# A change to a kernel

A Trainium2 kernel in raw Bass. Each change is traced through the code before it is run; then its result is given, and at the end why.

## The inputs

From the reference program:

~~~python
kernel_name = 'mk_gnn_resnorm_d2_gnn_r8_e627a1'
~~~

The reference program's inputs, by name, type and shape:

~~~text
x: float32 [6250, 64]
src: int32 [206250]
dst: int32 [206250]
edge_attr_64: float32 [206250, 64]
edge_type_4: int32 [206250]
L0_gnn_W1_w: float32 [64, 64]
L0_gnn_W1_b: float32 [64]
L0_gnn_W2_w: float32 [64, 64]
L0_gnn_W2_b: float32 [64]
L0_gnn_W_att_w: float32 [64, 64]
L0_gnn_W_att_b: float32 [64]
L0_gnn_a: float32 [128, 1]
L1_gnn_W_fc: float32 [64, 64]
L1_gnn_W_fcr: float32 [64, 64]
L1_gnn_loop_W: float32 [64, 64]
~~~

## The kernel

This version passes the check below. Parts that the changes do not touch are left out, as marked.

~~~python
import concourse.bass as bass
from concourse import mybir
from contextlib import ExitStack
P = 128
D = 64
N = 6250
E = 206250
TPC = 4
CH = TPC * P
NCH = -(-E // (2 * CH))
HT = NCH * TPC
HALF = HT * P
T = 2 * HT
SPC = 2 * TPC
NT = -(-N // P)
NPAD = NT * P
ACCW = NPAD + P
GT = 7
NG = NT // GT
XW = D + 2
BIG = float(2.0 ** 100)
NW = 32
META = 12
UNROLL = 4
HEAD = 2 * UNROLL
BLK = -(-T // P)
def lagged(m, u, lag):
    d = u - lag
    return m * UNROLL + d, d % 4, m + d // 4, d % 2, m * 2 + d // 2
def live(m, k):
    return not isinstance(m, int) or 0 <= k < NCH
def late(m, count):
    return not isinstance(m, int) or count > 0
def run_steps(eng, lags, step):
    total = NCH + lags
    loops = (NCH - HEAD) // UNROLL
    for s in range(HEAD):
        step(s // UNROLL, s % UNROLL)
    with eng.Fori(HEAD // UNROLL, HEAD // UNROLL + loops) as m:
        for u in range(UNROLL):
            step(m, u)
    for s in range(HEAD + loops * UNROLL, total):
        step(s // UNROLL, s % UNROLL)
def edge_loads(m, k):
    if not isinstance(m, int):
        return 2
    left = min(max(E - HALF - k * CH, 0), CH)
    return 1 + (left >= P) + (left % P > 0)
def whole_slots(m, k):
    return [s for s in range(SPC) if s % 2 == 0 or not isinstance(m, int) or HALF + k * CH + s // 2 * P < E]
assert HEAD + (NCH - HEAD) // UNROLL * UNROLL <= (E - HALF) // CH
class Chain:
    def __init__(self, eng, sem, base=0):
        self.eng, self.sem, self.base, self.n = eng, sem, base, 0
    def __call__(self, ins):
        ins.then_inc(self.sem, 1)
        self.n += 1
        self.eng.wait_ge(self.sem, self.base + self.n)
def gnn_kernel(nc, x, src, dst, edge_attr, edge_type, W1, b1, W2, b2, Watt, batt, a, Wfc, Wfcr, loopW, out):
    f32, i32, u32, bf16 = mybir.dt.float32, mybir.dt.int32, mybir.dt.uint32, mybir.dt.bfloat16
    ALU, ACT, AX = mybir.AluOpType, mybir.ActivationFunctionType, mybir.AxisListType
    ds = bass.ds
    xtab = nc.dram_tensor("xtab", (NPAD, XW), f32).ap()
    htab = nc.dram_tensor("htab", (NPAD, D), f32).ap()
    negd = nc.dram_tensor("negd", (2 * HALF,), bf16).ap()
    ctx = ExitStack()
    with ctx:
        def sb(name, shape, dt=f32):
            return ctx.enter_context(nc.sbuf_tensor(name, shape, dt))
        def sem(name):
            return ctx.enter_context(nc.semaphore(name))
# ... lines 72 to 74 left out
        relC = sb("relC", [P, T])
        meta = sb("meta", [1, NCH * META], i32)
        bnd = sb("bnd", [P, NCH])
        acc = [sb("accA", [P, ACCW]), sb("accB", [P, ACCW])]
        xs = sb("xs", [P, NT, D])
# ... lines 80 to 82 left out
        xtb = hh[:, :, :].rearrange("p a b -> p (a b)")[:, 0:NT * XW].rearrange("p (t c) -> p t c", c=XW)
        ident = sb("ident", [P, P])
# ... lines 85 to 87 left out
        ones = sb("ones", [1, P])
        W1b = sb("W1b", [D + 1, D + 1])
        W2b = sb("W2b", [D + 1, D])
        WH = sb("WH", [D, P])
        loopS = sb("loopS", [D, D])
        BD = sb("BD", [P, P])
        vdst = sb("vdst", [D, P])
        wl = sb("wl", [D, 5 * D + D + 1 + 2])
        wW1, wW2, wWfc = (wl[:, i * D:(i + 1) * D] for i in range(3))
        wWfcr = wl[:, 3 * D:5 * D]
        wAtt = wl[:, 5 * D:6 * D + 1]
        wa = wl[:, 6 * D + 1:6 * D + 3]
# ... lines 100 to 102 left out
        NF = 10752
        arena = sb("arena", [P, NF])
        at = [0]
        def carve(n, dt=f32):
            w = n if dt in (f32, i32, u32) else -(-n // 2)
            ap = arena[:, at[0]:at[0] + w]
            at[0] += w
            assert at[0] <= NF
            return ap if dt == f32 else ap.bitcast(dt)
# ... lines 112 to 117 left out
        neg = [sb(f"neg{i}", [P, CH + 1], bf16) for i in range(2)]
        F = [carve(CH) for _ in range(2)]
        M = [carve(CH) for _ in range(2)]
# ... lines 121 to 138 left out
        prodT = sb("prodT", [D + 1, GT * P])
        x1T = sb("x1T", [D, GT * P])
        big = sb("big", [P, ACCW])
        sdst = big
        at1 = [0]
        def carve1(n):
            ap = big[:, at1[0]:at1[0] + n]
            at1[0] += n
            assert at1[0] <= ACCW
            return ap
# ... lines 149 to 152 left out
        Y = carve1(CH)
        V = [carve1(SPC * P).rearrange("p (s c) -> p s c", c=P) for _ in range(2)]
# ... lines 155 to 157 left out
        drow = carve(HT * 2 + 1, i32)
        negs = carve(HT * 2, bf16)
        rows_dst = carve(BLK * P, i32).rearrange("p (b j) -> p b j", j=P)
        rowf = carve(BLK * P).rearrange("p (b j) -> p b j", j=P)
        dT = carve(T)
        rows_src = hh[:, :, :].rearrange("p a b -> p (a b)")[:, NT * XW:NT * XW + BLK * P].bitcast(i32).rearrange(
            "p (b j) -> p b j", j=P)
        XG = 25
        xv = arena[:, 0:XG * D].rearrange("p (t c) -> p t c", c=D)
        sums_ = sb("sums_", [P, NT])
        vsrc = sb("vsrc", [P, D + 2])
        ps = ctx.enter_context(nc.psum_tensor("ps", [P, 8 * 512], f32))
        def bank(i, a=0, b=512):
            return ps[:, i * 512 + a:i * 512 + b]
        s_const = sem("const_ready")
        s_clear = sem("totals_cleared")
        s_w = sem("weights_loaded")
        s_watt = sem("attention_weights_loaded")
        s_vsp = sem("vsrc_product")
        s_x = sem("x_loaded")
        s_drow = sem("dst_flat_loaded")
        s_pads = sem("pads_set")
        s_rsrc = sem("src_rows_loaded")
# ... lines 181 to 183 left out
        s_rowT = sem("rows_transposed")
        s_srcT = sem("src_table")
        s_dT = sem("dst_transposed_out")
        s_bcu = sem("bases_used")
        s_tab = sem("tables_ready")
        s_xpart = sem("x_in_table")
        s_xones = sem("ones_in_table")
        s_xv = sem("x_times_v")
        s_negs = sem("flags_ready")
        s_negd = sem("flags_stored")
        s_cont = sem("cont_loaded")
        s_bc = sem("bases_broadcast")
        s_wT = sem("weights_transposed")
        s_wS = sem("weights_ready")
        s_xT = sem("x_transposed")
        s_xTs = sem("xT_ready")
        s_sd = sem("sdst_product")
        s_sds = sem("sdst_ready")
        s_xtb = sem("xtab_built")
        s_xtd = sem("xtab_stored")
        s_dve = sem("dve_chain")
# ... lines 205 to 233 left out
        s_val = sem("values_ready")
        s_out = sem("out_stored")
        NCONST = 14
        XQ = -(-NPAD // 512)
        s_apart = sem("apart")
        def apart(eng):
            eng.sem_inc(s_apart, 1)
        block = ctx.enter_context(nc.Block())
        def v3(t):
            return t.rearrange("p (t c) -> p t c", c=D)
        def chunk_meta(eng, k, count):
            _, got = nc.values_load_multi_w_load_instructions(
                meta[0:1, ds(k * META, count)], engines=[eng.engine], min_val=0, max_val=N,
                skip_runtime_bounds_check_because="dst values, N for padding, or a difference of two")
            return got
        def table(t, k, step=1):
            return t[:, ds(k * SPC, SPC)]
        @block.sync
        def _(sp):
            def tiles_of(rows_, arr, done):
                whole = E // P // P * P
                nb, rest = whole // P, E // P - whole
                sp.dma_start(rows_[:, 0:nb, :], arr[0:whole * P].rearrange("(b q j) -> q b j", q=P, j=P)).then_inc(done, 16)
                sp.dma_start(rows_[0:rest, nb, :],
                             arr[whole * P:(whole + rest) * P].rearrange("(q j) -> q j", j=P)).then_inc(done, 16)
                sp.dma_start(rows_[rest:rest + 1, nb, 0:E % P],
                             arr[(whole + rest) * P:E].rearrange("(q j) -> q j", q=1)).then_inc(done, 16)
            for view, w in ((wAtt[:, 0:D], Watt), (wa[:, 0:1], a[0:D, :]), (wa[:, 1:2], a[D:2 * D, :]),
                            (wAtt[:, D:D + 1], batt.rearrange("(o i) -> o i", i=1))):
                sp.dma_start(view, w).then_inc(s_watt, 16)
            sp.wait_ge(s_const, 2)
            full = (NT - 1) * P
            sp.dma_start(xs[:, 0:NT - 1, :], x[0:full, :].rearrange("(t p) c -> p t c", p=P)).then_inc(s_x, 16)
            sp.dma_start(xs[0:N - full, NT - 1, :], x[full:N, :]).then_inc(s_x, 16)
            tiles_of(rows_src, src, s_rsrc)
            sp.wait_ge(s_const, 3)
            tiles_of(rows_dst, dst, s_rdst)
            sp.wait_ge(s_const, 5)
            EP = T
            full = E // EP
            for lo, hi in ((0, full // 16 * 16), (full // 16 * 16, full)):
                sp.dma_start(drow[lo:hi, 1:EP + 1],
                             dst[lo * EP:hi * EP].rearrange("(p e) -> p e", e=EP)).then_inc(s_drow, 16)
            sp.dma_start(drow[full:full + 1, 1:E - full * EP + 1],
                         dst[full * EP:E].rearrange("(p e) -> p e", p=1)).then_inc(s_drow, 16)
            last = dst[0:(P - 1) * EP].rearrange("(p e) -> p e", e=EP)[:, EP - 1:EP]
            with nc.allow_non_contiguous_dma(reason="one element per partition"):
                sp.dma_start(drow[1:113, 0:1], last[0:112, :]).then_inc(s_drow, 16)
                sp.dma_start(drow[113:P, 0:1], last[112:P - 1, :]).then_inc(s_drow, 16)
            sp.wait_ge(s_pads, 1)
            tiles_of(rows_src, edge_type, s_rtype)
            sp.wait_ge(s_xones, 1)
            for i, lo in enumerate(range(0, NT, XG)):
                hi = min(lo + XG, NT)
                sp.wait_ge(s_xpart, 1 + i)
                sp.wait_ge(s_xtb, 1 + i)
                sp.dma_start(xtab[lo * P:hi * P, :].rearrange("(t p) c -> p t c", p=P), xtb[:, lo:hi, :]).then_inc(s_xtd, 16)
            sp.wait_ge(s_negs, 1)
            sp.dma_start(negd.rearrange("(p e) -> p e", p=P), negs).then_inc(s_negd, 16)
            sp.wait_ge(s_negd, 16)
            sp.dma_start(cont[:, :], negd[HALF:HALF + 1].rearrange("(a b) -> a b", b=1).to_broadcast([P, 1])).then_inc(s_cont, 16)
            def load_flags(L, m, u):
                k, _, _, s2, n2 = lagged(m, u, 0)
                if live(m, k):
                    if late(m, n2):
                        sp.wait_ge(L["max_done"], k - 1)
                    for h in range(2):
                        part = negd[ds(h * HALF + k * CH, CH)].rearrange("(a e) -> a e", a=1)
                        sp.dma_start(neg[s2][h * D:(h + 1) * D, 0:CH], part.to_broadcast([D, CH])).then_inc(L[f"neg_loaded_{s2}"], 16)
# ... lines 303 to 324 left out
            for g in range(NG):
                sp.wait_ge(layers[1]["rows_done"], g + 1)
                full = min(GT, (N - g * GT * P) // P)
                sp.dma_start(out[g * GT * P:(g * GT + full) * P, :].rearrange("(t p) c -> p t c", p=P),
                             hs[:, g * GT:g * GT + full, :]).then_inc(s_out, 16)
            rest = N % P
            sp.dma_start(out[N - rest:N, :], hs[0:rest, NT - 1, :]).then_inc(s_out, 16)
            sp.wait_ge(s_out, 16 * (NG + 1))
        @block.gpsimd
        def _(g):
            g.memset(xs[:, NT - 1, :], 0.0).then_inc(s_const, 1)
            g.memset(rows_src[:, BLK - 1, :], 0).then_inc(s_const, 1)
            g.memset(rows_dst[:, BLK - 1, :], N).then_inc(s_const, 1)
            g.memset(drow, N).then_inc(s_const, 1)
            g.wait_ge(s_const, 4)
            g.memset(drow[0:1, 0:1], -1).then_inc(s_const, 1)
            g.memset(ident[:, :], 0.0).then_inc(s_const, 1)
            g.wait_ge(s_const, 6)
            g.affine_select(out=ident[:, :], in_=ident[:, :], compare_op=ALU.not_equal, fill=1.0,
                            base=0, pattern=[[-1, P]], channel_multiplier=1).then_inc(s_const, 1)
            g.iota(iota_i[:, :], pattern=[[1, P]], base=0, channel_multiplier=0).then_inc(s_const, 1)
            for t, value in ((ones[:, :], 1.0), (BD[:, :], 0.0), (bndM[:, :], -BIG), (neg[0][:, CH:CH + 1], 0.0),
                             (neg[1][:, CH:CH + 1], 0.0), (W1b[:, :], 0.0)):
                g.memset(t, value).then_inc(s_const, 1)
            g.memset(xtb[:, :, D:D + 1], 1.0).then_inc(s_xones, 1)
            g.memset(acc[1][:, :], 0.0).then_inc(s_clear, 1)
            def gather(L, tab, zz, m, u):
                k, s4, n4, _, _ = lagged(m, u, 0)
                if not live(m, k):
                    return
                g.wait_ge(L["ix_ready"], k + 1)
                if late(m, n4):
                    g.wait_ge(L["sum_done"] if zz is z0 else s_y, k - 3)
                apart(g)
                for s in whole_slots(m, k):
                    w = XW if zz is z0 else D
                    g.indirect_dma_start(zz[s4][:, s, 0:w], None, tab[:, :],
                                         bass.IndirectOffsetOnAxis(ap=ixb[s4][:, s:s + 1], axis=0)
                                         ).then_inc(L[f"z_loaded_{s4}"], 16)
            g.wait_ge(s_xtd, 32)
            run_steps(g, 0, lambda m, u: gather(layers[0], xtab, z0, m, u))
            def merge(L, t, rows_):
                if t < NG:
                    if t >= 2:
                        g.wait_ge(L["n_product"], t - 1)
                    cols = slice(t * GT * P, (t + 1) * GT * P)
                    g.tensor_tensor(merged[t % 2][0:rows_, :], acc[0][0:rows_, cols], acc[1][0:rows_, cols], ALU.add).then_inc(L["merged"], 1)
            L = layers[0]
            g.wait_ge(L["join_done"], 1)
            merge(L, 0, D + 1)
            merge(L, 1, D + 1)
            for t in range(NG):
                g.wait_ge(L["xn_ready"], t + 1)
                if t >= 2:
                    g.wait_ge(L["centred"], t - 1)
                g.tensor_tensor(v3(summed[t % 2]), v3(share[t % 2]), xs[:, t * GT:(t + 1) * GT, :], ALU.add).then_inc(L["sum_ready"], 1)
                merge(L, t + 2, D + 1)
            g.wait_ge(L["merged"], NG)
            g.memset(acc[1][:, :], 0.0).then_inc(L["rows_done"], 1)
            g.wait_ge(L["h_stored"], 16 * NG)
            run_steps(g, 0, lambda m, u: gather(layers[1], htab, z1, m, u))
            g.wait_ge(layers[1]["join_done"], 1)
            for t in range(NG):
                merge(layers[1], t, P)
        @block.scalar
        def _(act):
            chain = Chain(act, s_act)
            for view, w in ((wW1, W1), (wW2, W2), (wWfc, Wfc), (wWfcr[:, 0:D], Wfcr), (wWfcr[:, D:2 * D], Wfcr),
                            (loopS[:, :], loopW), (W2b[D:D + 1, :], b2.rearrange("(i o) -> i o", i=1))):
                act.dma_start(view, w).then_inc(s_w, 16)
            act.wait_ge(s_const, NCONST)
            act.dma_start(W1b[D:D + 1, 0:D], b1.rearrange("(i o) -> i o", i=1)).then_inc(s_w, 16)
            act.wait_ge(s_x, 32)
            for lo in range(0, NT, XG):
                hi = min(lo + XG, NT)
                act.activation(xtb[:, lo:hi, 0:D], xs[:, lo:hi, :], ACT.Copy).then_inc(s_xpart, 1)
            act.wait_ge(s_srcT, 1)
            for k in range(4):
                act.activation(ixb[k][:, :], table(srcT, k), ACT.Copy).then_inc(layers[0]["ix_ready"], 1)
            for q in range(XQ):
                w = min(512, NPAD - q * 512)
                act.wait_ge(s_xT, q + 1)
                act.activation(big[0:D, q * 512:q * 512 + w], bank(4 + q % 2, 0, w)[0:D, :], ACT.Copy).then_inc(s_xTs, 1)
            for q in range(XQ):
                w = min(512, NPAD - q * 512)
                act.wait_ge(s_sd, q + 1)
                act.activation(sdst[:, q * 512:q * 512 + w], bank(4 + q % 2, 0, w), ACT.Identity, bias=vsrc[:, D + 1:D + 2],
                               scale=0.125).then_inc(s_sds, 1)
            def copy_params(L, m, u):
                k, s4, n4, _, _ = lagged(m, u, 0)
                if live(m, k):
                    if late(m, n4):
                        act.wait_ge(L[f"z_loaded_{s4}"], n4 * (16 * SPC))
                        act.wait_ge(L["onehot_ready"], (k - 3) * SPC)
                    if L is layers[1] or late(m, n4):
                        act.activation(ixb[s4][:, :], table(srcT, k), ACT.Copy).then_inc(L["ix_ready"], 1)
                    act.activation(relb[s4][:, :], table(relT, k), ACT.Copy).then_inc(L["rel_ready"], 1)
                    act.activation(relc[s4][:, :], table(relC, k), ACT.Copy).then_inc(L["rel_ready"], 1)
            def exp_fac(L, m, u, lag):
                k, _, _, s2, n2 = lagged(m, u, lag)
                if live(m, k):
                    act.wait_ge(L["fac_product"], k + 1)
                    if late(m, n2):
                        act.wait_ge(L["acc_done"], (k - 1) * SPC)
                    act.activation(fac[:, 2 * s2:2 * s2 + 2], bank(7, 0, 2), ACT.Exp,
                                   scale=-1.0).then_inc(L["fac_ready"], 1)
            def step0(m, u):
                L = layers[0]
# ... lines 433 to 450 left out
            def join_exp(L):
                act.wait_ge(L["join_ready"], 1)
                act.activation(join[:, 6:8], join[:, 4:6], ACT.Exp).then_inc(L["join_exp"], 1)
            def square_and_root(L, t):
                act.wait_ge(L["centred"], t + 1)
                if t >= 2:
                    act.wait_ge(L["var_ready"], t - 1)
                act.activation(square[t % 2], ybuf[t % 2], ACT.Square).then_inc(L["squared"], 1)
                act.wait_ge(L["var_ready"], t + 1)
                act.activation(small[t % 2][:, 4 * GT:5 * GT], small[t % 2][:, 3 * GT:4 * GT], ACT.Sqrt).then_inc(L["std_ready"], 1)
            L = layers[0]
# ... lines 462 to 481 left out
            def step1(m, u):
                L = layers[1]
# ... lines 484 to 504 left out
            L = layers[1]
# ... lines 506 to 509 left out
        def _(pe):
            pe.wait_ge(s_const, NCONST)
            def rows_transposed(n):
                pe.wait_ge(s_rowf, n)
                for b in range(BLK):
                    q = min(P, T - b * P)
                    last = pe.transpose(ps[:, b * P:b * P + q], rowf[0:q, b, :], ident[0:q, 0:q])
                last.then_inc(s_rowT, 1)
            pe.wait_ge(s_watt, 16 * 4)
            pe.matmul(bank(7, 0, D + 1), wa[:, 0:1].to_broadcast([D, P]), wAtt, start=True, stop=True)
            pe.matmul(bank(7, D + 1, D + 2), wa[:, 1:2].to_broadcast([D, P]), wAtt[:, D:D + 1], start=True, stop=True).then_inc(s_vsp, 1)
            rows_transposed(1)
            pe.wait_ge(s_w, 16 * 8)
            for i, w in enumerate((wW1, wW2, wWfc)):
                pe.transpose(bank(6, i * D, (i + 1) * D)[0:D, :], w, ident[0:D, 0:D])
            pe.transpose(bank(6, 3 * D, 4 * D), wWfcr, ident[0:D, 0:D])
            pe.matmul(bank(6, 4 * D, 4 * D + 1)[0:D, :], wAtt[:, 0:D], wa[:, 1:2], start=True, stop=True)
            pe.matmul(bank(6, 5 * D, 6 * D)[0:D, :], wWfc, loopS[:, :], start=True, stop=True).then_inc(s_wT, 1)
            pe.wait_ge(s_x, 32)
            for q in range(XQ):
                if q >= 2:
                    pe.wait_ge(s_xTs, q - 1)
                for t in range(4 * q, min(4 * q + 4, NT)):
                    last = pe.transpose(bank(4 + q % 2, (t % 4) * P, (t % 4 + 1) * P)[0:D, :], xs[:, t, :], ident[:, :])
                last.then_inc(s_xT, 1)
            def sdst_products(lo, hi):
                for q in range(lo, hi):
                    w = min(512, NPAD - q * 512)
                    if q >= 2:
                        pe.wait_ge(s_sds, q - 1)
                    pe.matmul(bank(4 + q % 2, 0, w), vdst[:, :], big[0:D, q * 512:q * 512 + w],
                              start=True, stop=True).then_inc(s_sd, 1)
            def bases(h):
                for b in range(0, HT, 512):
                    w = min(512, HT - b)
                    last = pe.matmul(ps[:, 6 * 512 + b:6 * 512 + b + w], ones[0:1, :], dT[0:1, h * HT + b:h * HT + b + w],
                                     start=True, stop=True)
                last.then_inc(s_bc, 1)
            pe.wait_ge(s_srcT, 1)
            rows_transposed(2)
            pe.wait_ge(s_wS, 1)
            pe.wait_ge(s_xTs, XQ)
            sdst_products(0, 2)
            pe.wait_ge(s_dT, 1)
            bases(0)
            sdst_products(2, 4)
            rows_transposed(3)
            pe.wait_ge(s_bcu, 1)
            bases(1)
            sdst_products(4, XQ)
            def fac_products(L, m, u, lag):
                k, _, _, s2, n2 = lagged(m, u, lag)
                if live(m, k):
                    pe.wait_ge(L["drop_ready"], k + 1)
                    if late(m, k):
                        pe.wait_ge(L["fac_ready"], k)
                    for h in range(2):
                        last = pe.matmul(bank(7, h, h + 1), pick[:, h, :], drop[:, s2:s2 + 1], start=True, stop=True)
                    last.then_inc(L["fac_product"], 1)
# ... lines 569 to 587 left out
            def step0(m, u):
                L = layers[0]
# ... lines 590 to 606 left out
                    last.then_inc(s_mt, 1)
                fac_products(L, m, u, 2)
            pe.wait_ge(s_tab, 1)
            pe.wait_ge(s_sds, XQ)
            run_steps(pe, 3, step0)
            def join_products(L):
                pe.wait_ge(L["bnd_done"], NCH)
                pe.wait_ge(L["fac_ready"], NCH)
                pe.matmul(bank(7, 100, 101), pick[:, 0, :], F[(NCH - 1) % 2][:, CH - 1:CH], start=True, stop=True)
                pe.matmul(bank(7, 101, 102), pick[:, 1, :], bndM[:, (NCH - 1) % 2:(NCH - 1) % 2 + 1], start=True, stop=True).then_inc(L["join_product"], 1)
            L = layers[0]
            join_products(L)
            def n_products(t):
                pe.wait_ge(L["merged"], t + 1)
                if t >= 2:
                    pe.wait_ge(L["xn_ready"], t - 1)
                for i in range(GT):
                    last = pe.matmul(bank(t % 2, i * (D + 1), (i + 1) * (D + 1)), merged[t % 2][0:D + 1, i * P:(i + 1) * P], W1b[:, :],
                                     start=True, stop=True)
                last.then_inc(L["n_product"], 1)
# ... lines 627 to 656 left out
            def step1(m, u):
                L = layers[1]
# ... lines 659 to 694 left out
            L = layers[1]
# ... lines 696 to 703 left out
        @block.vector
        def _(dve):
            chain = Chain(dve, s_dve)
            dve.memset(acc[0][:, :], 0.0)
            dve.memset(prodT[D:D + 1, :], 1.0)
            dve.wait_ge(s_const, NCONST)
            dve.tensor_copy(iota[:, :], iota_i[:, :])
            for h in range(2):
                dve.tensor_copy(pick[:, h, :].rearrange("p (a c) -> p a c", a=2),
                                ident[:, h * D:(h + 1) * D].unsqueeze(1).to_broadcast([P, 2, D]))
            metas = meta[:, :].rearrange("p (k n) -> p k n", n=META)
            def halves(t):
                return [t.rearrange("p (t h) -> p h t", h=2)[:, h, :] for h in range(2)]
            dve.wait_ge(s_vsp, 1)
            dve.tensor_copy(vsrc[:, 0:D], bank(7, 0, D))
            chain(dve.tensor_scalar(vsrc[:, D:D + 2], bank(7, D, D + 2), 0.125, None, ALU.mult))
            dve.wait_ge(s_x, 32)
            for t in range(0, NT, XG):
                n = min(XG, NT - t)
                chain(dve.tensor_tensor(xv[:, 0:n, :], xs[:, t:t + n, :], vsrc[:, 0:D].unsqueeze(1).to_broadcast([P, n, D]), ALU.mult))
                chain(dve.tensor_reduce(sums_[:, t:t + n], xv[:, 0:n, :], AX.X, ALU.add))
                dve.tensor_scalar(xtb[:, t:t + n, D + 1], sums_[:, t:t + n], 0.125, vsrc[:, D:D + 1],
                                  ALU.mult, ALU.add).then_inc(s_xtb, 1)
            dve.wait_ge(s_rsrc, 48)
            chain(dve.tensor_copy(rowf, rows_src))
            dve.sem_inc(s_rowf, 1)
            dve.memset(rows_src[:, BLK - 1, :], 1).then_inc(s_pads, 1)
            dve.wait_ge(s_rowT, 1)
            for h in range(2):
                last = dve.tensor_copy(halves(srcT)[h], ps[:, h * HT:(h + 1) * HT])
            chain(last)
# ... lines 735 to 739 left out
            dve.tensor_copy(WH[:, 0:D], bank(6, 2 * D, 3 * D)[0:D, :])
            dve.tensor_copy(WH[:, D:P], bank(6, 5 * D, 6 * D)[0:D, :])
            dve.tensor_copy(BD[0:D, 0:D], bank(6, 3 * D, 4 * D)[0:D, :])
            dve.tensor_copy(BD[D:P, D:P], bank(6, 3 * D, 4 * D)[D:P, :])
            chain(dve.tensor_copy(vdst[:, :], bank(6, 4 * D, 4 * D + 1)[0:D, :].to_broadcast([D, P])))
            dve.sem_inc(s_wS, 1)
            dve.wait_ge(s_rdst, 48)
            dve.wait_ge(s_rowT, 1)
            chain(dve.tensor_copy(rowf, rows_dst))
            dve.sem_inc(s_rowf, 1)
            dve.wait_ge(s_rowT, 2)
            chain(dve.tensor_copy(dT, ps[:, 0:T]))
            dve.sem_inc(s_dT, 1)
            dve.wait_ge(s_rtype, 48)
            chain(dve.tensor_copy(rowf, rows_src))
            dve.sem_inc(s_rowf, 1)
            for h in range(2):
                dve.wait_ge(s_bc, h + 1)
                base = ps[:, 6 * 512:6 * 512 + HT]
                dve.tensor_tensor(halves(relT)[h], dT[:, h * HT:(h + 1) * HT], base, ALU.subtract)
                chain(dve.tensor_tensor(halves(relC)[h].rearrange("p (k i) -> p k i", i=TPC),
                                        dT[:, h * HT:(h + 1) * HT].rearrange("p (k i) -> p k i", i=TPC),
                                        base[:, ::TPC].unsqueeze(2).to_broadcast([P, NCH, TPC]), ALU.subtract))
                if h == 1:
                    chain(dve.tensor_copy(join[:, 0:1], base[:, 0:1]))
                    chain(dve.tensor_scalar(bnd[:, :], base[:, ::TPC], join[:, 0:1], -BIG, ALU.not_equal, ALU.mult))
                dve.sem_inc(s_bcu, 1)
                row = dT[0:1, h * HT:(h + 1) * HT].rearrange("p (k i) -> p k i", i=TPC)
                dve.tensor_copy(metas[:, :, 1:1 + SPC].rearrange("p k (i h) -> p h k i", h=2)[:, h, :, :], row)
                nxt = dT[0:1, (h + 1) * HT - (NCH - 1) * TPC:(h + 1) * HT:TPC] if h else dT[0:1, TPC:HT + 1:TPC]
# ... lines 770 to 774 left out
            for h in range(2):
                last = dve.tensor_scalar(halves(biasT)[h], ps[:, h * HT:(h + 1) * HT], 0.0, 0.625, ALU.is_equal, ALU.mult)
            chain(last)
            dve.wait_ge(s_drow, 16 * 5)
            rf = rowf.rearrange("p b j -> p (b j)")[:, 0:T]
            chain(dve.tensor_tensor(rf, drow[:, 1:T + 1], drow[:, 0:T], ALU.not_equal))
            chain(dve.tensor_scalar(negs, rf, -BIG, None, ALU.mult))
            dve.sem_inc(s_negs, 1)
            dve.wait_ge(s_sds, XQ)
            chain(dve.memset(sdst[:, NPAD:ACCW], 0.0))
            dve.wait_ge(s_clear, 1)
            dve.wait_ge(s_negd, 16)
            dve.sem_inc(s_tab, 1)
            dve.wait_ge(s_cont, 16)
# ... lines 789 to 835 left out
            def step0(m, u):
                L = layers[0]
# ... lines 838 to 901 left out
            def join_halves(L, rows_, chain):
                dve.wait_ge(L["join_product"], 1)
                dve.wait_ge(L["acc_done"], NCH * SPC)
                chain(dve.tensor_copy(join[:, 0:2], bank(7, 100, 102)))
                chain(dve.tensor_tensor(join[:, 2:3], join[:, 0:1], cont[:, 0:1], ALU.add))
                chain(dve.tensor_tensor(join[:, 3:4], join[:, 2:3], join[:, 1:2], ALU.max))
                chain(dve.tensor_tensor(join[:, 4:5], join[:, 2:3], join[:, 3:4], ALU.subtract))
                chain(dve.tensor_tensor(join[:, 5:6], join[:, 1:2], join[:, 3:4], ALU.subtract))
                dve.sem_inc(L["join_ready"], 1)
                dve.wait_ge(L["join_exp"], 1)
                apart(dve)
                at_ = chunk_meta(dve, 0, 3)[2:]
                for h in range(2):
                    one = acc[h][0:rows_, ds(at_[0], 1)]
                    chain(dve.tensor_scalar(one, one, join[0:rows_, 6 + h:7 + h], None, ALU.mult))
            def spread(t):
                return t.unsqueeze(2).to_broadcast([P, GT, D])
            def centre(L, chain, t):
                y, sm = ybuf[t % 2], small[t % 2]
                chain(dve.tensor_reduce(sm[:, GT:2 * GT], v3(y), AX.X, ALU.add))
                chain(dve.tensor_scalar(sm[:, GT:2 * GT], sm[:, GT:2 * GT], 1.0 / D, None, ALU.mult))
                dve.tensor_tensor(v3(y), v3(y), spread(sm[:, GT:2 * GT]), ALU.subtract).then_inc(L["centred"], 1)
            def scale(L, chain, t, dest):
                y, sm = ybuf[t % 2], small[t % 2]
                dve.wait_ge(L["squared"], t + 1)
                chain(dve.tensor_reduce(sm[:, 2 * GT:3 * GT], v3(square[t % 2]), AX.X, ALU.add))
                dve.tensor_scalar(sm[:, 3 * GT:4 * GT], sm[:, 2 * GT:3 * GT], 1.0 / D, 1e-5, ALU.mult, ALU.add).then_inc(L["var_ready"], 1)
                dve.wait_ge(L["std_ready"], t + 1)
                chain(dve.reciprocal(sm[:, 4 * GT:5 * GT], sm[:, 4 * GT:5 * GT]))
                return dve.tensor_tensor(dest, v3(y), spread(sm[:, 4 * GT:5 * GT]), ALU.mult)
            L = layers[0]
            chain = Chain(dve, L["dve_epi"])
            join_halves(L, D + 1, chain)
            dve.sem_inc(L["join_done"], 1)
# ... lines 936 to 974 left out
            def step1(m, u):
                L = layers[1]
# ... lines 977 to 1009 left out
            L = layers[1]
# ... lines 1011 to 1030 left out
_INS = ['x', 'src', 'dst', 'edge_attr_64', 'edge_type_4', 'L0_gnn_W1_w', 'L0_gnn_W1_b', 'L0_gnn_W2_w', 'L0_gnn_W2_b',
        'L0_gnn_W_att_w', 'L0_gnn_W_att_b', 'L0_gnn_a', 'L1_gnn_W_fc', 'L1_gnn_W_fcr', 'L1_gnn_loop_W']
_OUTS = [((N, D), 'float32')]
def kernel(**inputs):
# ... lines 1035 to 1040 left out
    for name in _INS:
        a = _np.ascontiguousarray(inputs[name])
        arrays[f"in_{name}_dram"] = a
        args.append(nc.dram_tensor(f"in_{name}_dram", a.shape, _mybir.dt.from_np(a.dtype), kind="ExternalInput").ap())
    for i, (shape, dtype) in enumerate(_OUTS):
        dt = _mybir.dt.from_np(_np.dtype(dtype))
        args.append(nc.dram_tensor(f"out_{i}_dram", shape, dt, kind="ExternalOutput").ap())
# ... lines 1048 to 1052 left out
~~~

## The check

Each version is built for the chip and then run in the instruction-level simulator with its race detector on. The run must end, and the outputs must be finite and agree with the reference within bounds. A version can fail by a data race, a semaphore race, a deadlock, NaN or inf, wrong values, a read of memory that it has not written, or a refusal by the build. The simulator fills memory that was never written with NaN and refuses most reads of bytes that still belong to an earlier tile.

## Change 1, to the kernel above

~~~diff
--- before.py
+++ after.py
@@ -63,6 +63,7 @@
     xtab = nc.dram_tensor("xtab", (NPAD, XW), f32).ap()
     htab = nc.dram_tensor("htab", (NPAD, D), f32).ap()
     negd = nc.dram_tensor("negd", (2 * HALF,), bf16).ap()
+    sdd = nc.dram_tensor("sdd", (NPAD,), f32).ap()
     ctx = ExitStack()
     with ctx:
         def sb(name, shape, dt=f32):
@@ -91,7 +92,6 @@
         WH = sb("WH", [D, P])
         loopS = sb("loopS", [D, D])
         BD = sb("BD", [P, P])
-        vdst = sb("vdst", [D, P])
         wl = sb("wl", [D, 5 * D + D + 1 + 2])
         wW1, wW2, wWfc = (wl[:, i * D:(i + 1) * D] for i in range(3))
         wWfcr = wl[:, 3 * D:5 * D]
@@ -140,6 +140,7 @@
         x1T = sb("x1T", [D, GT * P])
         big = sb("big", [P, ACCW])
         sdst = big
+        xp = big[:, 0:NT * D].rearrange("p (t c) -> p t c", c=D)
         at1 = [0]
         def carve1(n):
             ap = big[:, at1[0]:at1[0] + n]
@@ -164,8 +165,11 @@
             "p (b j) -> p b j", j=P)
         XG = 25
         xv = arena[:, 0:XG * D].rearrange("p (t c) -> p t c", c=D)
-        sums_ = sb("sums_", [P, NT])
-        vsrc = sb("vsrc", [P, D + 2])
+        xvd = big[:, NT * D:2 * NT * D].rearrange("p (t c) -> p t c", c=D)
+        vsd = sb("vsd", [P, 2, D + 1])
+        v_const = sb("v_const", [P, 2])
+        node_sum = sb("node_sum", [P, 2, NT])
+        sd_nodes = sb("sd_nodes", [P, NT])
         ps = ctx.enter_context(nc.psum_tensor("ps", [P, 8 * 512], f32))
         def bank(i, a=0, b=512):
             return ps[:, i * 512 + a:i * 512 + b]
@@ -174,6 +178,7 @@
         s_w = sem("weights_loaded")
         s_watt = sem("attention_weights_loaded")
         s_vsp = sem("vsrc_product")
+        s_xp = sem("x_by_partition_loaded")
         s_x = sem("x_loaded")
         s_drow = sem("dst_flat_loaded")
         s_pads = sem("pads_set")
@@ -184,21 +189,21 @@
         s_rowT = sem("rows_transposed")
         s_srcT = sem("src_table")
         s_dT = sem("dst_transposed_out")
-        s_bcu = sem("bases_used")
         s_tab = sem("tables_ready")
         s_xpart = sem("x_in_table")
         s_xones = sem("ones_in_table")
-        s_xv = sem("x_times_v")
+        s_vs = sem("attention_vectors_ready")
         s_negs = sem("flags_ready")
         s_negd = sem("flags_stored")
         s_cont = sem("cont_loaded")
         s_bc = sem("bases_broadcast")
         s_wT = sem("weights_transposed")
         s_wS = sem("weights_ready")
-        s_xT = sem("x_transposed")
-        s_xTs = sem("xT_ready")
-        s_sd = sem("sdst_product")
-        s_sds = sem("sdst_ready")
+        s_xd = sem("x_times_vdst")
+        s_sdn = sem("sdst_by_node")
+        s_sdd = sem("sdst_stored")
+        s_sdl = sem("sdst_everywhere")
+        s_xpad = sem("x_padding_set")
         s_xtb = sem("xtab_built")
         s_xtd = sem("xtab_stored")
         s_dve = sem("dve_chain")
@@ -234,7 +239,6 @@
         s_val = sem("values_ready")
         s_out = sem("out_stored")
         NCONST = 14
-        XQ = -(-NPAD // 512)
         s_apart = sem("apart")
         def apart(eng):
             eng.sem_inc(s_apart, 1)
@@ -261,14 +265,22 @@
             for view, w in ((wAtt[:, 0:D], Watt), (wa[:, 0:1], a[0:D, :]), (wa[:, 1:2], a[D:2 * D, :]),
                             (wAtt[:, D:D + 1], batt.rearrange("(o i) -> o i", i=1))):
                 sp.dma_start(view, w).then_inc(s_watt, 16)
+            sp.wait_ge(s_xpad, 1)
+            full = N // NT
+            for lo, hi in ((0, full // 16 * 16), (full // 16 * 16, full)):
+                sp.dma_start(xp[lo:hi, :, :], x[lo * NT:hi * NT, :].rearrange("(p t) c -> p t c", t=NT)).then_inc(s_xp, 16)
+            sp.dma_start(xp[full:full + 1, 0:N - full * NT, :],
+                         x[full * NT:N, :].rearrange("(p t) c -> p t c", p=1)).then_inc(s_xp, 16)
             sp.wait_ge(s_const, 2)
-            full = (NT - 1) * P
-            sp.dma_start(xs[:, 0:NT - 1, :], x[0:full, :].rearrange("(t p) c -> p t c", p=P)).then_inc(s_x, 16)
-            sp.dma_start(xs[0:N - full, NT - 1, :], x[full:N, :]).then_inc(s_x, 16)
             tiles_of(rows_src, src, s_rsrc)
-            sp.wait_ge(s_const, 3)
             tiles_of(rows_dst, dst, s_rdst)
-            sp.wait_ge(s_const, 5)
+            sp.wait_ge(s_xones, 1)
+            for i, lo in enumerate(range(0, NT, XG)):
+                hi = min(lo + XG, NT)
+                sp.wait_ge(s_xpart, 1 + i)
+                sp.wait_ge(s_xtb, 1 + i)
+                sp.dma_start(xtab.rearrange("(p t) c -> p t c", p=P)[:, lo:hi, :], xtb[:, lo:hi, :]).then_inc(s_xtd, 16)
+            sp.wait_ge(s_const, 4)
             EP = T
             full = E // EP
             for lo, hi in ((0, full // 16 * 16), (full // 16 * 16, full)):
@@ -282,12 +294,11 @@
                 sp.dma_start(drow[113:P, 0:1], last[112:P - 1, :]).then_inc(s_drow, 16)
             sp.wait_ge(s_pads, 1)
             tiles_of(rows_src, edge_type, s_rtype)
-            sp.wait_ge(s_xones, 1)
-            for i, lo in enumerate(range(0, NT, XG)):
-                hi = min(lo + XG, NT)
-                sp.wait_ge(s_xpart, 1 + i)
-                sp.wait_ge(s_xtb, 1 + i)
-                sp.dma_start(xtab[lo * P:hi * P, :].rearrange("(t p) c -> p t c", p=P), xtb[:, lo:hi, :]).then_inc(s_xtd, 16)
+            sp.wait_ge(s_sdn, 1)
+            sp.dma_start(sdd.rearrange("(p t) -> p t", p=P), sd_nodes[:, :]).then_inc(s_sdd, 16)
+            sp.wait_ge(s_sdd, 16)
+            sp.wait_ge(s_xpart, 2)
+            sp.dma_start(sdst[:, 0:NPAD], sdd.rearrange("(o n) -> o n", o=1).to_broadcast([P, NPAD])).then_inc(s_sdl, 16)
             sp.wait_ge(s_negs, 1)
             sp.dma_start(negd.rearrange("(p e) -> p e", p=P), negs).then_inc(s_negd, 16)
             sp.wait_ge(s_negd, 16)
@@ -332,22 +343,25 @@
             sp.wait_ge(s_out, 16 * (NG + 1))
         @block.gpsimd
         def _(g):
-            g.memset(xs[:, NT - 1, :], 0.0).then_inc(s_const, 1)
             g.memset(rows_src[:, BLK - 1, :], 0).then_inc(s_const, 1)
             g.memset(rows_dst[:, BLK - 1, :], N).then_inc(s_const, 1)
             g.memset(drow, N).then_inc(s_const, 1)
-            g.wait_ge(s_const, 4)
+            g.wait_ge(s_const, 3)
             g.memset(drow[0:1, 0:1], -1).then_inc(s_const, 1)
             g.memset(ident[:, :], 0.0).then_inc(s_const, 1)
-            g.wait_ge(s_const, 6)
+            g.wait_ge(s_const, 5)
             g.affine_select(out=ident[:, :], in_=ident[:, :], compare_op=ALU.not_equal, fill=1.0,
                             base=0, pattern=[[-1, P]], channel_multiplier=1).then_inc(s_const, 1)
             g.iota(iota_i[:, :], pattern=[[1, P]], base=0, channel_multiplier=0).then_inc(s_const, 1)
             for t, value in ((ones[:, :], 1.0), (BD[:, :], 0.0), (bndM[:, :], -BIG), (neg[0][:, CH:CH + 1], 0.0),
-                             (neg[1][:, CH:CH + 1], 0.0), (W1b[:, :], 0.0)):
+                             (neg[1][:, CH:CH + 1], 0.0), (W1b[:, :], 0.0), (xs[:, NT - 1, :], 0.0)):
                 g.memset(t, value).then_inc(s_const, 1)
             g.memset(xtb[:, :, D:D + 1], 1.0).then_inc(s_xones, 1)
             g.memset(acc[1][:, :], 0.0).then_inc(s_clear, 1)
+            g.wait_ge(s_xp, 48)
+            g.wait_ge(s_vs, 1)
+            g.tensor_tensor(xvd, xp, vsd[:, 1:2, 0:D].to_broadcast([P, NT, D]), ALU.mult).then_inc(s_xd, 1)
+            g.memset(acc[0][:, :], 0.0).then_inc(s_clear, 1)
             def gather(L, tab, zz, m, u):
                 k, s4, n4, _, _ = lagged(m, u, 0)
                 if not live(m, k):
@@ -394,22 +408,16 @@
                 act.dma_start(view, w).then_inc(s_w, 16)
             act.wait_ge(s_const, NCONST)
             act.dma_start(W1b[D:D + 1, 0:D], b1.rearrange("(i o) -> i o", i=1)).then_inc(s_w, 16)
-            act.wait_ge(s_x, 32)
+            act.wait_ge(s_xp, 48)
             for lo in range(0, NT, XG):
                 hi = min(lo + XG, NT)
-                act.activation(xtb[:, lo:hi, 0:D], xs[:, lo:hi, :], ACT.Copy).then_inc(s_xpart, 1)
+                act.activation(xtb[:, lo:hi, 0:D], xp[:, lo:hi, :], ACT.Copy).then_inc(s_xpart, 1)
             act.wait_ge(s_srcT, 1)
             for k in range(4):
                 act.activation(ixb[k][:, :], table(srcT, k), ACT.Copy).then_inc(layers[0]["ix_ready"], 1)
-            for q in range(XQ):
-                w = min(512, NPAD - q * 512)
-                act.wait_ge(s_xT, q + 1)
-                act.activation(big[0:D, q * 512:q * 512 + w], bank(4 + q % 2, 0, w)[0:D, :], ACT.Copy).then_inc(s_xTs, 1)
-            for q in range(XQ):
-                w = min(512, NPAD - q * 512)
-                act.wait_ge(s_sd, q + 1)
-                act.activation(sdst[:, q * 512:q * 512 + w], bank(4 + q % 2, 0, w), ACT.Identity, bias=vsrc[:, D + 1:D + 2],
-                               scale=0.125).then_inc(s_sds, 1)
+            full = (NT - 1) * P
+            act.dma_start(xs[:, 0:NT - 1, :], x[0:full, :].rearrange("(t p) c -> p t c", p=P)).then_inc(s_x, 16)
+            act.dma_start(xs[0:N - full, NT - 1, :], x[full:N, :]).then_inc(s_x, 16)
             def copy_params(L, m, u):
                 k, s4, n4, _, _ = lagged(m, u, 0)
                 if live(m, k):
@@ -517,46 +525,22 @@
                 last.then_inc(s_rowT, 1)
             pe.wait_ge(s_watt, 16 * 4)
             pe.matmul(bank(7, 0, D + 1), wa[:, 0:1].to_broadcast([D, P]), wAtt, start=True, stop=True)
-            pe.matmul(bank(7, D + 1, D + 2), wa[:, 1:2].to_broadcast([D, P]), wAtt[:, D:D + 1], start=True, stop=True).then_inc(s_vsp, 1)
+            pe.matmul(bank(7, D + 1, 2 * D + 2), wa[:, 1:2].to_broadcast([D, P]), wAtt, start=True, stop=True).then_inc(s_vsp, 1)
             rows_transposed(1)
             pe.wait_ge(s_w, 16 * 8)
             for i, w in enumerate((wW1, wW2, wWfc)):
                 pe.transpose(bank(6, i * D, (i + 1) * D)[0:D, :], w, ident[0:D, 0:D])
             pe.transpose(bank(6, 3 * D, 4 * D), wWfcr, ident[0:D, 0:D])
-            pe.matmul(bank(6, 4 * D, 4 * D + 1)[0:D, :], wAtt[:, 0:D], wa[:, 1:2], start=True, stop=True)
             pe.matmul(bank(6, 5 * D, 6 * D)[0:D, :], wWfc, loopS[:, :], start=True, stop=True).then_inc(s_wT, 1)
-            pe.wait_ge(s_x, 32)
-            for q in range(XQ):
-                if q >= 2:
-                    pe.wait_ge(s_xTs, q - 1)
-                for t in range(4 * q, min(4 * q + 4, NT)):
-                    last = pe.transpose(bank(4 + q % 2, (t % 4) * P, (t % 4 + 1) * P)[0:D, :], xs[:, t, :], ident[:, :])
-                last.then_inc(s_xT, 1)
-            def sdst_products(lo, hi):
-                for q in range(lo, hi):
-                    w = min(512, NPAD - q * 512)
-                    if q >= 2:
-                        pe.wait_ge(s_sds, q - 1)
-                    pe.matmul(bank(4 + q % 2, 0, w), vdst[:, :], big[0:D, q * 512:q * 512 + w],
-                              start=True, stop=True).then_inc(s_sd, 1)
-            def bases(h):
-                for b in range(0, HT, 512):
-                    w = min(512, HT - b)
-                    last = pe.matmul(ps[:, 6 * 512 + b:6 * 512 + b + w], ones[0:1, :], dT[0:1, h * HT + b:h * HT + b + w],
-                                     start=True, stop=True)
-                last.then_inc(s_bc, 1)
             pe.wait_ge(s_srcT, 1)
             rows_transposed(2)
             pe.wait_ge(s_wS, 1)
-            pe.wait_ge(s_xTs, XQ)
-            sdst_products(0, 2)
             pe.wait_ge(s_dT, 1)
-            bases(0)
-            sdst_products(2, 4)
+            for b in range(-(-T // 512)):
+                w = min(512, T - b * 512)
+                last = pe.matmul(bank(4 + b, 0, w), ones[0:1, :], dT[0:1, b * 512:b * 512 + w], start=True, stop=True)
+            last.then_inc(s_bc, 1)
             rows_transposed(3)
-            pe.wait_ge(s_bcu, 1)
-            bases(1)
-            sdst_products(4, XQ)
             def fac_products(L, m, u, lag):
                 k, _, _, s2, n2 = lagged(m, u, lag)
                 if live(m, k):
@@ -607,7 +591,6 @@
                     last.then_inc(s_mt, 1)
                 fac_products(L, m, u, 2)
             pe.wait_ge(s_tab, 1)
-            pe.wait_ge(s_sds, XQ)
             run_steps(pe, 3, step0)
             def join_products(L):
                 pe.wait_ge(L["bnd_done"], NCH)
@@ -704,30 +687,35 @@
         @block.vector
         def _(dve):
             chain = Chain(dve, s_dve)
-            dve.memset(acc[0][:, :], 0.0)
-            dve.memset(prodT[D:D + 1, :], 1.0)
+            dve.memset(xp[96:P, N % NT:NT, :], 0.0).then_inc(s_xpad, 1)
+            dve.memset(sdst[:, NPAD:ACCW], 0.0)
+            dve.wait_ge(s_vsp, 1)
+            chain(dve.tensor_copy(vsd[:, :, :], bank(7, 0, 2 * D + 2).rearrange("p (v c) -> p v c", v=2)))
+            chain(dve.tensor_scalar(v_const[:, :], vsd[:, :, D], 0.125, None, ALU.mult))
+            dve.sem_inc(s_vs, 1)
+            dve.wait_ge(s_xp, 48)
+            for t in range(0, NT, XG):
+                n = min(XG, NT - t)
+                chain(dve.tensor_tensor(xv[:, 0:n, :], xp[:, t:t + n, :], vsd[:, 0:1, 0:D].to_broadcast([P, n, D]), ALU.mult))
+                chain(dve.tensor_reduce(node_sum[:, 0, t:t + n], xv[:, 0:n, :], AX.X, ALU.add))
+                dve.tensor_scalar(xtb[:, t:t + n, D + 1], node_sum[:, 0, t:t + n], 0.125, v_const[:, 0:1],
+                                  ALU.mult, ALU.add).then_inc(s_xtb, 1)
             dve.wait_ge(s_const, NCONST)
             dve.tensor_copy(iota[:, :], iota_i[:, :])
             for h in range(2):
                 dve.tensor_copy(pick[:, h, :].rearrange("p (a c) -> p a c", a=2),
                                 ident[:, h * D:(h + 1) * D].unsqueeze(1).to_broadcast([P, 2, D]))
+            dve.memset(prodT[D:D + 1, :], 1.0)
             metas = meta[:, :].rearrange("p (k n) -> p k n", n=META)
             def halves(t):
                 return [t.rearrange("p (t h) -> p h t", h=2)[:, h, :] for h in range(2)]
-            dve.wait_ge(s_vsp, 1)
-            dve.tensor_copy(vsrc[:, 0:D], bank(7, 0, D))
-            chain(dve.tensor_scalar(vsrc[:, D:D + 2], bank(7, D, D + 2), 0.125, None, ALU.mult))
-            dve.wait_ge(s_x, 32)
-            for t in range(0, NT, XG):
-                n = min(XG, NT - t)
-                chain(dve.tensor_tensor(xv[:, 0:n, :], xs[:, t:t + n, :], vsrc[:, 0:D].unsqueeze(1).to_broadcast([P, n, D]), ALU.mult))
-                chain(dve.tensor_reduce(sums_[:, t:t + n], xv[:, 0:n, :], AX.X, ALU.add))
-                dve.tensor_scalar(xtb[:, t:t + n, D + 1], sums_[:, t:t + n], 0.125, vsrc[:, D:D + 1],
-                                  ALU.mult, ALU.add).then_inc(s_xtb, 1)
             dve.wait_ge(s_rsrc, 48)
             chain(dve.tensor_copy(rowf, rows_src))
             dve.sem_inc(s_rowf, 1)
             dve.memset(rows_src[:, BLK - 1, :], 1).then_inc(s_pads, 1)
+            dve.wait_ge(s_xd, 1)
+            chain(dve.tensor_reduce(node_sum[:, 1, :], xvd, AX.X, ALU.add))
+            dve.tensor_scalar(sd_nodes[:, :], node_sum[:, 1, :], 0.125, v_const[:, 1:2], ALU.mult, ALU.add).then_inc(s_sdn, 1)
             dve.wait_ge(s_rowT, 1)
             for h in range(2):
                 last = dve.tensor_copy(halves(srcT)[h], ps[:, h * HT:(h + 1) * HT])
@@ -740,8 +728,7 @@
             dve.tensor_copy(WH[:, 0:D], bank(6, 2 * D, 3 * D)[0:D, :])
             dve.tensor_copy(WH[:, D:P], bank(6, 5 * D, 6 * D)[0:D, :])
             dve.tensor_copy(BD[0:D, 0:D], bank(6, 3 * D, 4 * D)[0:D, :])
-            dve.tensor_copy(BD[D:P, D:P], bank(6, 3 * D, 4 * D)[D:P, :])
-            chain(dve.tensor_copy(vdst[:, :], bank(6, 4 * D, 4 * D + 1)[0:D, :].to_broadcast([D, P])))
+            chain(dve.tensor_copy(BD[D:P, D:P], bank(6, 3 * D, 4 * D)[D:P, :]))
             dve.sem_inc(s_wS, 1)
             dve.wait_ge(s_rdst, 48)
             dve.wait_ge(s_rowT, 1)
@@ -753,9 +740,14 @@
             dve.wait_ge(s_rtype, 48)
             chain(dve.tensor_copy(rowf, rows_src))
             dve.sem_inc(s_rowf, 1)
+            dve.wait_ge(s_drow, 16 * 5)
+            differs = relC[:, :]
+            chain(dve.tensor_tensor(differs, drow[:, 1:T + 1], drow[:, 0:T], ALU.not_equal))
+            chain(dve.tensor_scalar(negs, differs, -BIG, None, ALU.mult))
+            dve.sem_inc(s_negs, 1)
+            dve.wait_ge(s_bc, 1)
             for h in range(2):
-                dve.wait_ge(s_bc, h + 1)
-                base = ps[:, 6 * 512:6 * 512 + HT]
+                base = ps[:, 4 * 512 + h * HT:4 * 512 + (h + 1) * HT]
                 dve.tensor_tensor(halves(relT)[h], dT[:, h * HT:(h + 1) * HT], base, ALU.subtract)
                 chain(dve.tensor_tensor(halves(relC)[h].rearrange("p (k i) -> p k i", i=TPC),
                                         dT[:, h * HT:(h + 1) * HT].rearrange("p (k i) -> p k i", i=TPC),
@@ -763,7 +755,6 @@
                 if h == 1:
                     chain(dve.tensor_copy(join[:, 0:1], base[:, 0:1]))
                     chain(dve.tensor_scalar(bnd[:, :], base[:, ::TPC], join[:, 0:1], -BIG, ALU.not_equal, ALU.mult))
-                dve.sem_inc(s_bcu, 1)
                 row = dT[0:1, h * HT:(h + 1) * HT].rearrange("p (k i) -> p k i", i=TPC)
                 dve.tensor_copy(metas[:, :, 1:1 + SPC].rearrange("p k (i h) -> p h k i", h=2)[:, h, :, :], row)
                 nxt = dT[0:1, (h + 1) * HT - (NCH - 1) * TPC:(h + 1) * HT:TPC] if h else dT[0:1, TPC:HT + 1:TPC]
@@ -775,14 +766,8 @@
             for h in range(2):
                 last = dve.tensor_scalar(halves(biasT)[h], ps[:, h * HT:(h + 1) * HT], 0.0, 0.625, ALU.is_equal, ALU.mult)
             chain(last)
-            dve.wait_ge(s_drow, 16 * 5)
-            rf = rowf.rearrange("p b j -> p (b j)")[:, 0:T]
-            chain(dve.tensor_tensor(rf, drow[:, 1:T + 1], drow[:, 0:T], ALU.not_equal))
-            chain(dve.tensor_scalar(negs, rf, -BIG, None, ALU.mult))
-            dve.sem_inc(s_negs, 1)
-            dve.wait_ge(s_sds, XQ)
-            chain(dve.memset(sdst[:, NPAD:ACCW], 0.0))
-            dve.wait_ge(s_clear, 1)
+            dve.wait_ge(s_sdl, 16)
+            dve.wait_ge(s_clear, 2)
             dve.wait_ge(s_negd, 16)
             dve.sem_inc(s_tab, 1)
             dve.wait_ge(s_cont, 16)
@@ -929,6 +914,7 @@
                 dve.wait_ge(L["std_ready"], t + 1)
                 chain(dve.reciprocal(sm[:, 4 * GT:5 * GT], sm[:, 4 * GT:5 * GT]))
                 return dve.tensor_tensor(dest, v3(y), spread(sm[:, 4 * GT:5 * GT]), ALU.mult)
+            dve.wait_ge(s_x, 32)
             L = layers[0]
             chain = Chain(dve, L["dve_epi"])
             join_halves(L, D + 1, chain)
~~~

### Trace

1. Hunks in order.
- DRAM `sdd` added; SBUF `vdst`, `sums_`, `vsrc` removed; `vsd`, `v_const`, `node_sum`, `sd_nodes` added; views `xp` = `big[:, 0:3136]` and `xvd` = `big[:, 3136:6272]`.
- Semaphores: `s_xp`, `s_vs`, `s_xd`, `s_sdn`, `s_sdd`, `s_sdl`, `s_xpad` added; `s_bcu`, `s_xv`, `s_xT`, `s_xTs`, `s_sd`, `s_sds` removed, with `XQ`.
- sync: `xp` loads, `xtab` stores moved earlier and re-laid out, `s_const` thresholds changed, `sdd` round trip.
- gpsimd: memsets reordered, `xvd` product, `acc[0]` clear.
- scalar: reads `xp`, loads `xs` late, drops the transposed-x and sdst loops.
- tensor: wider bank 7 product, bases in banks 4-7, sdst products gone.
- vector: new prologue, `differs` in `relC`, `s_clear` to 2, `s_x` wait before the epilogue.

2. Constants: NT=49, NPAD=6272, ACCW=6400, NCH=202, HT=808, T=1616, BLK=13. For `xp`, `full = N // NT` = 127, so the pieces are partitions 0-111, 112-126, and partition 127 with 6250-6223=27 rows. The memset `xp[96:P, N % NT:NT, :]` zeroes t=27..48 on partitions 96-127 first, and sync waits `s_xpad` 1 before loading. Partitions 96-126 are overwritten and 127 keeps its zeros. Three loads give `s_xp` 48, the value every reader waits for. Every byte of `xp` is written.

3. Does the `xtab` layout still match the indices? The table is viewed as `"(p t) c -> p t c"`, so row p*49+t holds node p*49+t, which is how `xp` was loaded. `sdd` uses the same order. Gathers by node number stay correct.

4. Do the `s_const` counts still mean the right thing? New order: rows_src 1, rows_dst 2, drow 3, drow[0,0] 4, ident 5, affine 6, iota 7, then seven memsets to 14 = NCONST. Waits: 3 before the drow[0,0] write, 5 before the affine, sync 2 before both row loads and 4 before drow. Each names the exact last producer needed.

5. Attention vectors. The second matmul now covers `bank(7, D + 1, 2 * D + 2)`, 65 columns; both fit one bank (130 columns). The second `start=True` clears bits, not data, as the Trainium skill's PSUM page states, and neither group accumulates later. Viewed with v=2, c=65: entries 0..63 are the sum over k of a[k]*Watt[k,c], entry 64 is batt·a. The old `vdst` product, `lhsT=wAtt[:, 0:D]`, gave the same sum, and the old scale 0.125 and bias reappear as `0.125, v_const[:, 1:2]`. The copy is chained before `v_const` and `s_vs`.

6. Vector prologue loop, t=0 (n=25) and t=25 (n=24): product chained, reduce chained, then `xtb` column D+1 with `s_xtb` 1, 2. The second trip rewrites `xv` after the first reduce's chain wait. Scalar writes columns 0..63, gpsimd column 64: disjoint. Sync waits `s_xones`, `s_xpart`, `s_xtb` before each store.

7. The loop now precedes vector's own `s_const` wait. Could gpsimd memsets still be touching arena[0:1600]? Vector waits `s_vsp`, which the tensor engine raises after `pe.wait_ge(s_const, NCONST)`, so those memsets are complete. A different concern is `iota_i`, formerly copied before `xv` was written; its allocation is not printed, so no overlap can be shown. `pick` and `iota` had to survive `xv` in the passing version.

8. The riskiest reuse: `sdst[:, 0:NPAD]` is filled by DMA over both `xp` and `xvd`. Readers: scalar (`s_xpart` 2, waited), vector's `xv` products (before `s_sdn` on vector, each chained), gpsimd's `xvd` product (`s_xd`, which vector waits before reducing), vector's reduce of `xvd` (chained before the `s_sdn` instruction). Sync waits `s_sdn` 1, then `s_sdd` 16 for the DRAM store, before the broadcast. Columns 6272..6399 come from vector's early memset and are outside the DMA. Consumers of layer 0 follow `s_tab`, raised after `s_sdl` 16. Ordered throughout.

9. PSUM. `-(-T // 512)` = 4 matmuls into banks 4-7, widths 512, 512, 512, 80, reading dT 0..1615 linearly; `base` for h=1 begins at 2048+808, matching dT[h*HT]. Bank 6 weights are read by vector before `s_wS`, which the tensor engine waits on; bank 7 was copied earlier still. `rows_transposed(3)` writes banks 0-3 after `s_dT`, whose copy is chained, while vector reads only banks 4-7. With separate columns for both halves, `s_bcu` has nothing left to guard. Later step writes to banks 4-7 follow `s_tab`.

10. `rowf` reuse: the third copy comes after `s_rowT` 2, the second after `s_rowT` 1. `differs = relC` is written and read under chains, then both halves of `relC` are rewritten. Could scalar's `copy_params` read `relC` too soon now that its `s_sd` waits are gone? The old waits covered only h=0 (`s_bcu` 1), never h=1, so they could not have been the guard. The guard lies in the left-out lines beside scalar's step0, which the diff leaves unchanged.

11. `acc[0]` is now cleared on gpsimd, second `s_clear` increment; vector waits 2 before `s_tab`, and the accumulating steps come after that. gpsimd reaches the clear after `s_xp` and `s_vs`, neither depending on gpsimd's later work.

12. `xs`: its tail memset is inside the 14, and scalar issues the loads after NCONST, so the 106-row tail load lands over finished zeros. The printed reader is gpsimd's `summed`, after `xn_ready`; vector waits `s_x` 32 before the epilogue that yields it.

13. Deadlock search. Sync: xp loads need only vector's first memset; row loads need gpsimd 2; `s_xtb`/`s_xpart` need `s_vsp`, NCONST and `s_xp`. Then drow, `s_pads` (after `s_rsrc`, already issued), edge_type, `s_sdn` (needs `s_xd`). After `s_sdn` vector needs `s_rdst`, `s_rtype`, `s_drow`, all issued by sync before its `s_sdn` wait. `s_negs` precedes vector's `s_sdl` wait, and sync issues the broadcast before waiting `s_negs`. The tensor engine's chain `s_srcT`, rowf 2, `s_dT`, rowf 3 follows vector's order, and vector raises `s_wS` before rowf 2. No cycle appears.

14. Build: memset at partition 96 for 32 partitions, gpsimd operands all in SBUF, broadcast source repeats only on the read side. SBUF changes by 1116-972 = 144 bytes per partition; the total cannot be formed from the printed lines.

15. Weighing: no fault found. The riskiest new access is the broadcast over `xp`/`xvd`, closed by `sp.wait_ge(s_sdn, 1)` with `sp.wait_ge(s_xpart, 2)`. Residual doubt is the unseen step bodies and allocations. The forecast is a pass.

Verdict before the run: it passes the check (chance of passing: 83 in 100).

### Result

The version passed the check.

## Why change 1 passed

A near version failed with a data race:

~~~text
RaceCondition: Single-core race (core 0)
READ(xs) without proper synchronization with prior op WRITE(xs) that updates x_loaded to 16, but this READ only waited on x_loaded >= 0. The prior op is SDMA packets on HWDGE queue of Activation (qActDynamicHW) engines 0,1,2,3,4,5,6,7,8,9,10,11,12,13,14,15 (#8 on engine 0).
Prior Instruction I-1249 : ACT DMACopy out=[dt.float32@xs_set:[[3136, 128], [64, 48], [1, 64]]] in=[dt.float32@in_x_dram_set:[[256, 32], [8192, 48], [1, 256]]] queue=qActDynamicHW mode=Copy oob_is_err=True cce_op=AluOpType.bypass single_packet=False dst_dge_shape=(262144, 4, 256, 48, 1048576, 32, 0, 1) ant_dge_precooked=False  update:S[x_loaded]+=16
[cut]
~~~

From that version to this one:

~~~diff
--- before.py
+++ after.py
@@ -714,4 +714,7 @@
             dve.sem_inc(s_rowf, 1)
             dve.memset(rows_src[:, BLK - 1, :], 1).then_inc(s_pads, 1)
+            dve.wait_ge(s_xd, 1)
+            chain(dve.tensor_reduce(node_sum[:, 1, :], xvd, AX.X, ALU.add))
+            dve.tensor_scalar(sd_nodes[:, :], node_sum[:, 1, :], 0.125, v_const[:, 1:2], ALU.mult, ALU.add).then_inc(s_sdn, 1)
             dve.wait_ge(s_rowT, 1)
             for h in range(2):
@@ -732,7 +735,4 @@
             chain(dve.tensor_copy(rowf, rows_dst))
             dve.sem_inc(s_rowf, 1)
-            dve.wait_ge(s_xd, 1)
-            chain(dve.tensor_reduce(node_sum[:, 1, :], xvd, AX.X, ALU.add))
-            dve.tensor_scalar(sd_nodes[:, :], node_sum[:, 1, :], 0.125, v_const[:, 1:2], ALU.mult, ALU.add).then_inc(s_sdn, 1)
             dve.wait_ge(s_rowT, 2)
             chain(dve.tensor_copy(dT, ps[:, 0:T]))
@@ -741,4 +741,9 @@
             chain(dve.tensor_copy(rowf, rows_src))
             dve.sem_inc(s_rowf, 1)
+            dve.wait_ge(s_drow, 16 * 5)
+            differs = relC[:, :]
+            chain(dve.tensor_tensor(differs, drow[:, 1:T + 1], drow[:, 0:T], ALU.not_equal))
+            chain(dve.tensor_scalar(negs, differs, -BIG, None, ALU.mult))
+            dve.sem_inc(s_negs, 1)
             dve.wait_ge(s_bc, 1)
             for h in range(2):
@@ -762,9 +767,4 @@
                 last = dve.tensor_scalar(halves(biasT)[h], ps[:, h * HT:(h + 1) * HT], 0.0, 0.625, ALU.is_equal, ALU.mult)
             chain(last)
-            dve.wait_ge(s_drow, 16 * 5)
-            rf = rowf.rearrange("p b j -> p (b j)")[:, 0:T]
-            chain(dve.tensor_tensor(rf, drow[:, 1:T + 1], drow[:, 0:T], ALU.not_equal))
-            chain(dve.tensor_scalar(negs, rf, -BIG, None, ALU.mult))
-            dve.sem_inc(s_negs, 1)
             dve.wait_ge(s_sdl, 16)
             dve.wait_ge(s_clear, 2)
@@ -915,4 +915,5 @@
                 chain(dve.reciprocal(sm[:, 4 * GT:5 * GT], sm[:, 4 * GT:5 * GT]))
                 return dve.tensor_tensor(dest, v3(y), spread(sm[:, 4 * GT:5 * GT]), ALU.mult)
+            dve.wait_ge(s_x, 32)
             L = layers[0]
             chain = Chain(dve, L["dve_epi"])
~~~

The weakest point is the late load of `xs`. The old prologue had `act.wait_ge(s_x, 32)`, `pe.wait_ge(s_x, 32)` and `dve.wait_ge(s_x, 32)`; all three left with the code that read `xs` early. The load is now issued from scalar after the index copies, and the printed reader is gpsimd's `summed` addition in the layer 0 epilogue, which itself waits only on `xn_ready` and `centred`.

The added `dve.wait_ge(s_x, 32)` before `join_halves(L, D + 1, chain)` closes it: both loads add 16, so 32 means both have landed. The order reaches gpsimd through `join_done`: vector raises it after the wait, and gpsimd's `g.wait_ge(L["join_done"], 1)` stands before its first `summed` addition. The producer of `xn_ready` is left out.

The near version lacks that line. Its message names the first of the two loads (48 tiles, `x_loaded` to 16) against a READ of `xs` that "only waited on x_loaded >= 0". The reading instruction is cut, so the message as printed does not say which reader it is. Having run the whole edge loop first orders nothing. The deciding rule is in the message, and the Trainium skill's DMA page agrees: only the full semaphore count says that the data has landed. The kernel before the change was protected by the prologue waits.

On a chip. No chip run of this version is shown, and a pass in the simulator leaves that open.

The trace in hindsight. The forecast was right. Step 12 decided it: it quotes vector's wait on `s_x` 32 ahead of the epilogue that feeds the `summed` reader, the line that the near version lacks. Recounted: 106 tail rows (6250 − 6144), 14 constants, 144 bytes of growth (1116 − 972), 4 matmuls of widths 512, 512, 512 and 80. Step 12's claim that this epilogue yields `xn_ready` rests on left-out lines, but the printed wait on `join_done` gives the order without it. Step 7 left open where `iota_i` lies, and step 10 left the guard on `relC` to left-out lines; the pass shows only that neither did harm in the simulator. Step 15 ranked the `xp`/`xvd` reuse as riskiest, which the near run does not bear out.

To carry over. When a change moves a load later and deletes the early code that waited for it, list every remaining reader of that buffer and check that some wait on the load's full count still precedes each one, directly or through another engine's semaphore.
